# A change to a kernel

A Trainium2 kernel in raw Bass. Each change is traced through the code before it is run; then its result is given, and at the end why.

## The inputs

The reference program's inputs, by name, type and shape:

~~~text
x: float32 [16, 128, 256]
ctx_512: float32 [16, 128, 64]
L0_attn_conv_w: float32 [8192, 1, 4]
L0_attn_w_qkv: float32 [256, 8192]
L0_attn_w_z: float32 [256, 4096]
L0_attn_w_b: float32 [256, 32]
L0_attn_w_a: float32 [256, 32]
L0_attn_w_out: float32 [4096, 256]
L0_attn_dt_bias: float32 [32]
L0_attn_A_log: float32 [32]
L0_attn_norm_w: float32 [128]
L0_ffn_Wr: float32 [256, 7]
L0_ffn_br: float32 [7]
L0_ffn_gate_bias: float32 [7]
L0_ffn_Wup: float32 [7, 256, 256]
L0_ffn_bup: float32 [7, 256]
L0_ffn_Wgate: float32 [7, 256, 256]
L0_ffn_bgate: float32 [7, 256]
L0_ffn_Wdown: float32 [7, 256, 256]
L0_ffn_bdown: float32 [7, 256]
L0_ffn_Wsu: float32 [256, 256]
L0_ffn_bsu: float32 [256]
L0_ffn_Wsg: float32 [256, 256]
L0_ffn_bsg: float32 [256]
L0_ffn_Wsd: float32 [256, 256]
L0_ffn_bsd: float32 [256]
~~~

## The kernel

This version passes the check below. Parts that the changes do not touch are left out, as marked.

~~~python
import concourse.bass as bass
from concourse import mybir
from contextlib import ExitStack
B, S, H = 16, 128, 256
HV, HK = 32, 16
NSTEP = 4 * HK
LAG3, LAG4 = 8, 9
EARLY = 5
SLOTS = 9
RING = 12
NT = NSTEP + LAG4
NEG = -1.0e30
C_ONE, C_NW, C_M2, C_MQ, C_M1, C_PH, C_MH = 0, 1, 2, 3, 7, 9, 13
C_DG, C_NK, C_R2, C_SK, C_NQ, C_SS, C_RR, C_XS = 184, 24, 32, 144, 48, 96, 112, 128
# ... lines 15 to 58 left out
def decoder_layer(nc, x, ctx_kv, conv_w, w_qkv, w_z, w_b, w_a, w_out, dt_bias, a_log, norm_w,
# ... lines 60 to 67 left out
    with st:
# ... lines 69 to 76 left out
        def at(t, off, dims, p0=0, pn=128):
            w = width[t.name]
            return bass.AP(t, p0 * w + off, [[w, pn]] + [list(d) for d in dims])
# ... lines 80 to 82 left out
        def ps(i, off=0, dims=((1, 512),), p0=0, pn=128):
            return at(PS[i], off, dims, p0, pn)
        sem = {k: st.enter_context(nc.semaphore("s_" + k)) for k in SEMS}
# ... lines 86 to 92 left out
        Y = sb("Y", B, H)
# ... lines 94 to 96 left out
        U1 = sb("U1", 8, 32)
# ... lines 98 to 100 left out
        A1 = sb("A1", 2, 4, 128)
        A2 = sb("A2", 2, 4, 128)
        SQ = sb("SQ", 4, 2, 128)
        Q2 = sb("Q2", 4, 128)
# ... lines 105 to 111 left out
        CW = sb("CW", 64, 4)
        IDN = sb("IDN", 128)
        TRI = sb("TRI", 128)
        SM = sb("SM", 208)
# ... lines 116 to 129 left out
        one = at(SM, C_ONE, [[1, 1]])
# ... lines 131 to 149 left out
        with nc.Block() as block:
            @block.sync
            def _(sp):
# ... lines 153 to 163 left out
                def load_kq(hk):
                    if hk:
                        sp.wait_ge(sem["lo_kq"], hk)
                    for i, c in enumerate((HK * 128 + hk * 128, hk * 128)):
                        sp.dma_start(at(WR, W_KQ + i * 128, [[256, 2], [1, 128]]),
                                     w_qkv[:, c:c + 128].rearrange("(k p) n -> p k n", p=128)).then_inc(sem["ld_kq"], 16)
# ... lines 170 to 182 left out
                def load_wo(hk):
                    if hk >= 2:
                        sp.wait_ge(sem["out_mm"], 2 * (4 * (hk - 2) + 3) + 2)
# ... lines 186 to 238 left out
                load_kq(0)
# ... lines 240 to 249 left out
                for n in range(NT):
                    m, k = n - LAG3, n - LAG4
# ... lines 252 to 262 stand in the diff
                    if 0 <= vn < NSTEP:
                        load_ta(vn)
# ... lines 265 to 268 left out
                        load_rows(n + 2)
                    if 0 <= k < NSTEP and k % 4 == 3 and k // 4 + 2 < HK:
# ... lines 271 to 278 stand in the diff
                        sp.wait_ge(sem["kq_mm"], 2 * NSTEP)
                        sp.wait_ge(sem["bp"], 2 * NSTEP)
# ... lines 281 to 303 left out
            def _(pool):
# ... lines 305 to 313 left out
                def scale_wo(hk):
# ... lines 315 to 318 left out
                    pool.tensor_scalar(w, w, at(SM, C_NW, [[1, 1]]), 1.0, ALU.mult, ALU.mult).then_inc(sem["wo_scaled"], 1)
                def decay(n):
                    hk, g = divmod(n, 4)
                    o = (n % 2) * 1024
                    ap3 = at(EB, o, [[512, 2], [128, 4], [1, 128]])
                    pool.wait_ge(ld_rows[n % 2], 32 * (n // 2 + 1))
                    if n == 0:
                        pool.wait_ge(sem["sp"], 12)
                    pool.tensor_tensor(ap3, ap3, at(HJ, 4 * g * 32 + 2 * hk, [[1, 2], [32, 4], [0, 128]]),
                                       ALU.add).then_inc(sem["dec"], 1)
                    ap2 = at(EB, o, [[128, 8], [1, 128]])
                    pool.wait_ge(sem["dec"], 2 * n + 1)
                    pool.affine_select(out=ap2, in_=ap2, compare_op=ALU.is_ge, fill=NEG, base=0, pattern=[[0, 8], [1, 128]],
                                       channel_multiplier=-1).then_inc(sem["dec"], 1)
                def block_keys(b):
                    for hf in range(2):
# ... lines 335 to 340 left out
                        pool.tensor_tensor(at(KB, hf * 2048, [[128, 16], [1, 128]]),
                                           at(X, 512 + (b % 2) * 256 + hf * 128, [[0, 16], [1, 128]]),
                                           q(Q_MK, [[1, 16], [0, 128]]), ALU.mult).then_inc(sem["kb"], 1)
# ... lines 344 to 347 left out
                pool.memset(one, 1.0).then_inc(cst, 1)
                pool.memset(at(SM, C_M2, [[1, 1]]), 1.0).then_inc(cst, 1)
                select(at(SM, C_M2, [[1, 1]]), [[0, 1]], -64, 1, 0.0, ALU.is_ge, 7)
                pool.memset(at(SM, C_PH, [[1, 4]]), 0.5).then_inc(cst, 1)
                pool.memset(at(SM, C_MH, [[1, 8]]), -0.5).then_inc(cst, 1)
                pool.wait_ge(cst, 9)
# ... lines 354 to 359 stand in the diff
                    s1, s3, sv = n < NSTEP, 0 <= m < NSTEP, 0 <= vn < NSTEP
                    if n % 4 == 3 and n + 1 < NSTEP:
                        split_lo("kq", W_KQ, n // 4 + 1)
                    if s1:
# ... lines 364 to 368 left out
                        pool.tensor_tensor(at(Q2, 0, [[1, 512]]), qh, qh, ALU.mult).then_inc(sem["sq"], 1)
# ... lines 370 to 372 left out
                        pool.tensor_tensor(at(SM, C_SK + (n % 8) * 4, [[1, 4]]), at(SM, C_NK, [[1, 4]]),
                                           at(SM, C_PH, [[1, 4]]), ALU.pow).then_inc(sem["sk"], 1)
                    if sv and vn % 4 == 3 and vn + 1 < NSTEP:
# ... lines 376 to 386 stand in the diff
                        scale_wo(1)
                    if s3:
                        xs, rr, szp = at(SM, C_XS, [[1, 8]]), at(SM, C_RR, [[1, 8]]), at(SZ, (m % 2) * 1024, [[128, 8], [1, 128]])
                        xs2 = at(SM, C_XS, [[2, 4], [1, 2]])
                        pool.wait_ge(sem["ss"], m + 1)
                        pool.tensor_scalar(xs, at(SM, C_SS, [[1, 8]]), 1.0 / 128, 1.0, ALU.mult, ALU.mult).then_inc(sem["xs"], 1)
                        pool.wait_ge(sem["xs"], 2 * m + 1)
                        pool.wait_ge(sem["nq"], m + 1)
                        pool.tensor_tensor(xs2, xs2, at(SM, C_NQ + (m % RING) * 4, [[1, 4], [0, 2]]), ALU.add).then_inc(sem["xs"], 1)
                        pool.wait_ge(sem["xs"], 2 * m + 2)
                        pool.tensor_tensor(rr, xs, at(SM, C_MH, [[1, 8]]), ALU.pow).then_inc(sem["rr"], 1)
                        pool.wait_ge(sem["rr"], m + 1)
                        pool.tensor_tensor(szp, szp, at(SM, C_RR, [[1, 8], [0, 128]]), ALU.mult).then_inc(sem["on"], 1)
                    if NSTEP - 4 <= k < NSTEP:
                        g = k % 4
                        pool.wait_ge(sem["ln_v"], g + 1)
                        pool.tensor_tensor(q(Q_RS + 4 * g, [[1, 4]]), q(Q_RS + 4 * g, [[1, 4]]), at(SM, C_MH, [[1, 4]]),
                                           ALU.pow).then_inc(sem["ln_pow"], 1)
                    if m == NSTEP - 2:
# ... lines 406 to 408 left out
                        pool.wait_ge(sem["kq_mm"], 2 * NSTEP)
# ... lines 410 to 423 left out
                for kind, a, i in mixed_steps():
                    if kind == "n":
                        block_keys(a)
                    elif kind == "v" and i == 7:
                        pool.wait_ge(sem["ln0"], 4 * a + 3)
                        pool.tensor_tensor(q(Q_RS2, [[1, 1]]), q(Q_RS2, [[1, 1]]), at(SM, C_MH, [[1, 1]]),
                                           ALU.pow).then_inc(sem["pow0"], 1)
                    elif kind == "f":
                        for b in range(4 * a, 4 * a + 4):
                            rs = q(Q_RS2 + 50 + b % 4, [[1, 1]])
                            pool.wait_ge(sem["ln1"], 4 * b + 3)
                            pool.tensor_tensor(rs, rs, at(SM, C_MH, [[1, 1]]), ALU.pow).then_inc(sem["pow1"], 1)
            @block.scalar
            def _(act):
                def split_hi(name, off, j):
# ... lines 439 to 445 left out
                    act.activation(at(WH, off, [[1, 512]]), at(WR, off, [[1, 512]]), ACT.Copy).then_inc(sem["hi_" + name], 1)
                def kq_tap3(n):
                    back = n - 2 if n < 6 else n - 1
                    if back >= 0:
                        act.wait_ge(sem["kq_mm"], 2 * back + 2)
                    if n == 0:
                        act.wait_ge(sem["ld_small"], 96)
                    for i, tile in enumerate((HK + n // 4, n // 4)):
                        act.wait_ge(sem["kq_proj"], 2 * n + 1 + i)
                        act.activation(at(kq_buf(n), i * 512, [[1, 512]]), ps(i), ACT.Copy,
                                       scale=at(CW, tile * 4 + 3, [[1, 1]])).then_inc(sem["kq_tap3"], 1)
                def decay_exp(n):
                    act.wait_ge(sem["dec"], 2 * n + 2)
                    act.activation(at(EB, (n % 2) * 1024, full), at(EB, (n % 2) * 1024, full), ACT.Exp).then_inc(sem["dec_exp"], 1)
                def x1_T(b):
# ... lines 461 to 463 left out
                    if b == 0:
                        act.wait_ge(sem["inv"], INV_OPS * HK)
                    act.activation(at(X, (b % 2) * 256, [[1, 256]]), ps(4, 0, [[1, 256]]), ACT.Copy,
                                   scale=8.0 ** -0.5).then_inc(sem["x1_T"], 1)
                    if b >= 2:
                        act.wait_ge(sem["kb"], 2 * (b - 1))
                    act.activation(at(X, 512 + (b % 2) * 256, [[1, 256]]), ps(4, 256, [[1, 256]]), ACT.Copy).then_inc(sem["x1_T"], 1)
                for i in range(8):
                    act.wait_ge(sem["x_raw"], i + 1)
                    act.activation(at(XH, i * 512, [[1, 512]]), at(BP, i * 512, [[1, 512]]), ACT.Copy).then_inc(sem["x_hi"], 1)
# ... lines 474 to 479 left out
                act.activation(at(SZ, 1024, full), at(SZ, 1024, full), ACT.Exp, scale=-1.0).then_inc(sem["pre"], 1)
                act.activation(at(SM, C_AL, [[1, 32]]), at(SM, C_AL, [[1, 32]]), ACT.Exp).then_inc(sem["pre"], 1)
                act.wait_ge(sem["sp"], 1)
                act.activation(at(X, 0, full), at(TM, 0, full), ACT.Ln).then_inc(sem["pre"], 1)
                for n in range(NT):
                    m, k = n - LAG3, n - LAG4
                    vn = m + 1
                    s1, s3, s4, sv = n < NSTEP, 0 <= m < NSTEP, 0 <= k < NSTEP, 0 <= vn < NSTEP
                    if n % 4 == 3 and n + 1 < NSTEP:
                        split_hi("kq", W_KQ, n // 4 + 1)
                    if s3:
# ... lines 491 to 495 left out
                    if s1:
                        act.wait_ge(sem["kq_conv"], 6 * n + 6)
                        act.activation(at(kq_buf(n), 0, full), at(kq_buf(n), 0, full), ACT.Silu).then_inc(sem["kq_silu"], 1)
                        if n < EARLY:
                            kq_tap3(n + 1)
                    if s3:
                        act.wait_ge(sem["t64"], m + 1)
                        act.activation(at(TA, 0, [[64, 8], [1, 32]], 32, 32), ps(6, 256, [[1, 256]], 32, 32),
                                       ACT.Copy).then_inc(sem["t64_sb"], 1)
                    if sv:
                        if vn:
                            act.wait_ge(sem["v_tr"], 2 * vn)
                        for i in range(2):
                            act.wait_ge(sem["v_proj"], 2 * vn + 1 + i)
                            act.activation(at(A2, i * 512, [[1, 512]]), ps(i), ACT.Copy,
                                           scale=at(CW, (32 + 2 * (vn // 4) + i) * 4 + 3, [[1, 1]])).then_inc(sem["v_tap3"], 1)
                    if s3:
                        act.wait_ge(sem["u2"], m + 1)
                        act.activation(at(U2, 0, [[1, 512]], 64, 64), ps(7, 0, [[1, 512]], 64, 64), ACT.Copy,
                                       scale=-1.0).then_inc(sem["u2_sb"], 1)
# ... lines 516 to 527 stand in the diff
                        split_hi("z", W_Z, 0)
# ... lines 529 to 541 stand in the diff
                        for i in range(2):
                            act.wait_ge(sem["d_mm"], 2 * m + 1 + i)
                            act.activation(at(DL, i * 512, [[1, 512]]), ps(4 + i), ACT.Copy).then_inc(sem["delta"], 1)
# ... lines 545 to 547 left out
                    if EARLY <= n and n + 1 < NSTEP:
                        kq_tap3(n + 1)
                    if sv:
# ... lines 551 to 553 left out
                        for b in range(4):
                            act.wait_ge(sem["v_tr"], 2 * vn + 1 + b // 2)
                            act.activation(at(VV, b * 256, [[1, 256]]), ps(4 + b // 2, (b % 2) * 256, [[1, 256]]), ACT.Copy,
                                           scale=at(SM, C_SK + (vn % 8) * 4 + b, [[1, 1]])).then_inc(sem["vv"], 1)
                    if s3:
# ... lines 559 to 562 left out
                        for pr in pr8:
                            t = act.activation(at(DL, pr * 128, [[1, 128]]), at(SZ, (m % 2) * 1024 + pr * 128, [[1, 128]]),
                                               ACT.Square, accum_out=at(SM, C_SS + pr, [[1, 1]]))
                        t.then_inc(sem["ss"], 1)
                    if m == NSTEP - 1:
                        act.wait_ge(sem["ld_ctx"], 16)
                        act.wait_ge(sem["o_mm"], 2 * (NSTEP - 7) + 2)
                        for g in range(4):
                            act.activation(at(BP, 8 * g, [[32, 128], [1, 8]]), at(TI, 0, [[8, 128], [1, 8]]),
                                           ACT.Copy).then_inc(sem["ctx_rep"], 1)
                        x1_T(0)
                for kind, a, i in mixed_steps():
# ... lines 575 to 582 left out
                    elif kind == "w" and i % 2:
# ... lines 584 to 586 left out
                        act.activation(at(WT, i * 512, [[1, 512]]), ps(5 + i % 3), ACT.Copy).then_inc(sem["wt_act"], 1)
                    elif kind == "n":
                        x1_T(a)
                    elif kind == "r0":
                        for kt in range(2):
# ... lines 592 to 594 left out
                            act.activation(at(x2_buf(a), kt * 512, [[1, 512]]), ps(2 + kt), ACT.Copy).then_inc(sem["x2_T"], 1)
                    elif kind == "r2":
                        act.wait_ge(sem["route"], 22 * a + 19)
                        act.activation(q(Q_T, [[8, 4], [1, 7]]), q(Q_G, [[8, 4], [1, 7]]), ACT.Exp).then_inc(sem["route_exp"], 1)
                    elif kind == "r3":
# ... lines 600 to 602 left out
                        act.activation(at(U2, 0, [[1, 512]], 0, 8), ps(2, 0, [[1, 512]], 0, 8), ACT.Copy).then_inc(sem["p_T"], 1)
# ... lines 604 to 618 left out
            def _(dve):
                def tap(name, n, buf, tiles, s):
                    for i, tile in enumerate(tiles):
# ... lines 622 to 626 left out
                        dve.scalar_tensor_tensor(acc, ps(i, 0, [[128, 4], [1, 128 - s]]), at(CW, tile * 4 + 3 - s, [[1, 1]]), acc,
                                                 ALU.mult, ALU.add).then_inc(sem[name + "_conv"], 1)
                def kq_tap(n, s):
                    tap("kq", n, kq_buf(n), (HK + n // 4, n // 4), s)
# ... lines 631 to 633 left out
                def inverse(j):
                    dve.wait_ge(sem["ld_xb"], 16 * (j + 1))
                    if j:
# ... lines 637 to 643 stand in the diff
                        nb, blk = 16 // s, 66 * s
                        for it in range(min(nb, s)):
                            if nb <= s:
                                o, xo, to = it * s ** 3, it * blk + s, it * blk
                                dims = ([[s * s, s], [s, s], [1, s]], [[1, s], [0, s], [32, s]], [[0, s], [32, s], [1, s]])
                            else:
                                o, xo, to = it * s * s, s + it, 0
                                dims = ([[s ** 3, nb], [s, s], [1, s]], [[blk, nb], [0, s], [32, s]], [[blk, nb], [32, s], [1, s]])
# ... lines 652 to 663 stand in the diff
                                dims = ([[s * s, s], [s, s], [1, s]], [[1, s], [0, s], [32, s]], [[0, s], [1, s], [s, s]])
                            else:
                                o, xo, to = it * s * s, s * 33 + it, 0
                                dims = ([[s ** 3, nb], [s, s], [1, s]], [[blk, nb], [0, s], [32, s]], [[s * s, nb], [1, s], [s, s]])
# ... lines 668 to 691 stand in the diff
                        dve.tensor_tensor(at(TM, 0, [[16 * kn, 4], [kn, 16], [1, kn]]),
# ... lines 693 to 712 stand in the diff
                        dve.wait_ge(sem["kq_mm"], 2 * NSTEP)
                    for b in range(4 * g, 4 * g + 4):
                        t = dve.bn_stats(q(Q_ST + 6 * b, [[1, 6]]), y_row(b))
# ... lines 716 to 721 left out
                    dve.tensor_scalar(q(Q_RS + 4 * g, [[1, 4]]), q(Q_AG + 8 * g + 1, [[2, 4]]), 1e-5, None,
                                      ALU.add).then_inc(sem["ln_v"], 1)
                def apply_x1(g):
                    dve.wait_ge(sem["ln_pow"], g + 1)
                    for b in range(4 * g, 4 * g + 4):
                        dve.tensor_scalar(y_row(b), y_row(b), q(Q_AG + 2 * b, [[1, 1]]), q(Q_RS + b, [[1, 1]]),
                                          ALU.subtract, ALU.mult).then_inc(sem["x1"], 1)
                def norm_rows(b, stats, aggr, rs, ln, power):
# ... lines 730 to 733 left out
                    dve.tensor_scalar(q(rs, [[1, 1]]), q(aggr + 1, [[1, 1]]), 1e-5, None, ALU.add).then_inc(ln, 1)
                    dve.wait_ge(power, b + 1)
                    dve.tensor_scalar(y_row(b), y_row(b), q(aggr, [[1, 1]]), q(rs, [[1, 1]]), ALU.subtract,
                                      ALU.mult).then_inc(ln, 1)
# ... lines 738 to 750 left out
                for half in range(2):
                    dve.wait_ge(sem["ba_ps"], half + 1)
                    dve.tensor_scalar(at(SZ, half * 512, [[64, 8], [1, 32]]), ps(half, 0, [[64, 8], [1, 32]]), -1.0, None,
                                      ALU.mult).then_inc(sem["ab"], 1)
                    dve.tensor_tensor(at(SZ, half * 512 + 32, [[64, 8], [1, 32]]), ps(half, 32, [[64, 8], [1, 32]]),
                                      at(SM, C_DT, [[0, 8], [1, 32]]), ALU.add).then_inc(sem["ab"], 1)
# ... lines 757 to 759 left out
                dve.tensor_scalar(tm, az, 1.0, None, ALU.add).then_inc(spl, 1)
                dve.wait_ge(pre, 4)
                dve.tensor_scalar(tm, tm, -1.0, None, ALU.add).then_inc(spl, 1)
# ... lines 763 to 765 left out
                dve.tensor_tensor(tm, tm, tiny, ALU.add).then_inc(spl, 1)
                dve.tensor_tensor(lnx, lnx, tiny, ALU.add).then_inc(spl, 1)
# ... lines 768 to 770 left out
                dve.tensor_tensor(az, az, lnx, ALU.mult).then_inc(spl, 1)
                dve.wait_ge(spl, 7)
                dve.tensor_tensor(az, az, tm, ALU.mult).then_inc(spl, 1)
                dve.wait_ge(spl, 8)
                dve.scalar_tensor_tensor(at(SZ, 0, full), at(SZ, 0, full), 0.0, az, ALU.max, ALU.add).then_inc(spl, 1)
                dve.wait_ge(spl, 9)
                dve.scalar_tensor_tensor(at(TM, 0, [[32, 16], [1, 32]]), at(SZ, 32, [[64, 16], [1, 32]]), -1.0,
                                         at(SM, C_AL, [[0, 16], [1, 32]]), ALU.mult, ALU.mult).then_inc(spl, 1)
# ... lines 779 to 781 left out
                dve.scalar_tensor_tensor(at(HJ, 0, [[32, 16], [1, 32]]), at(TM, 512, [[32, 16], [1, 32]]), -1.0,
                                         at(SZ, 0, [[64, 16], [1, 32]]), ALU.mult, ALU.subtract).then_inc(spl, 1)
# ... lines 784 to 786 left out
                for n in range(NT):
                    m, k = n - LAG3, n - LAG4
# ... lines 789 to 835 stand in the diff
                                dve.wait_ge(sem["kq_mm"], 2 * n + 1 + b // 2)
                            dve.scalar_tensor_tensor(at(SQ, b * 256, [[1, 128]]), ps(2 + b // 2, (b % 2) * 256, [[1, 128]]), 1.0, idn,
                                                     ALU.mult, ALU.mult, accum_out=at(SM, C_DG + b, [[1, 1]])).then_inc(sem["dg"], 1)
# ... lines 839 to 841 left out
                        dve.tensor_scalar(at(SM, C_NK, [[1, 4]]), at(SM, C_DG, [[1, 4]]), 1e-6, None, ALU.add).then_inc(sem["nk"], 1)
                        dve.wait_ge(sem["nk"], n + 1)
                        if n:
                            dve.wait_ge(sem["kqs"], 4 * n)
                        dve.reciprocal(at(SM, C_R2, [[1, 4]]), at(SM, C_NK, [[1, 4]])).then_inc(sem["r2"], 1)
                    if s3:
                        dve.wait_ge(sem["tt128"], m + 1)
                        dve.tensor_copy(at(TTF, 64, [[128, 8], [1, 64]], 0, 64),
# ... lines 850 to 856 stand in the diff
                        if n >= SLOTS:
                            dve.wait_ge(sem["o_mm"], 2 * (n - SLOTS) + 2)
                        for v in range(2):
                            dve.tensor_tensor(slot(n, v * 256, [[512, 4], [128, 2], [1, 128]]),
# ... lines 861 to 876 stand in the diff
                            dve.wait_ge(sem["o_mm"], 2 * m + 1 + i)
# ... lines 878 to 885 stand in the diff
                        apply_x1(3)
                    if m == NSTEP - 1:
# ... lines 888 to 894 left out
                def top(f, c):
# ... lines 896 to 900 left out
                    dve.tensor_tensor(r(Q_T), r(Q_T), q(Q_W8, [[0, 4], [1, 7]]), ALU.mult).then_inc(rt, 1)
# ... lines 902 to 906 left out
                    dve.scalar_tensor_tensor(r(Q_BG), r(f), NEG, r(Q_BG), ALU.mult, ALU.add).then_inc(rt, 1)
                for kind, a, i in mixed_steps():
# ... lines 909 to 919 left out
                    elif kind == "v" and i == 7:
# ... lines 921 to 924 left out
                        dve.tensor_tensor(q(Q_XO, [[8, 32], [1, 8]]), ps(4, 0, [[9, 32], [1, 8]]), q(Q_RC, [[1, 32], [0, 8]]),
                                          ALU.mult).then_inc(att, 1)
                        dve.wait_ge(att, 3 * a + 2)
                        dve.tensor_tensor(y_row(a), y_row(a), q(Q_XO, [[1, 256]]), ALU.add).then_inc(att, 1)
                        dve.wait_ge(att, 3 * a + 3)
                        norm_rows(a, Q_ST2, Q_AG2, Q_RS2, sem["ln0"], sem["pow0"])
                    elif kind == "r1":
                        c = 22 * a
                        dve.wait_ge(sem["gate_mm"], a + 1)
                        dve.tensor_tensor(r(Q_G), ps(1, 0, [[8, 4], [1, 7]]), q(Q_BR, [[0, 4], [1, 7]]), ALU.add).then_inc(rt, 1)
                        dve.wait_ge(rt, c + 1)
                        dve.tensor_tensor(r(Q_BG), r(Q_G), q(Q_GB, [[0, 4], [1, 7]]), ALU.add).then_inc(rt, 1)
# ... lines 937 to 941 left out
                        dve.tensor_tensor(r(Q_F1), r(Q_F1), r(Q_F2), ALU.add).then_inc(rt, 1)
                        dve.wait_ge(rt, c + 15)
                        dve.tensor_scalar(r(Q_F1), r(Q_F1), -NEG, NEG, ALU.mult, ALU.add).then_inc(rt, 1)
                        dve.wait_ge(rt, c + 16)
                        dve.tensor_tensor(r(Q_G), r(Q_G), r(Q_F1), ALU.add).then_inc(rt, 1)
# ... lines 947 to 950 left out
                    elif kind == "r2":
                        c = 22 * a + 19
                        dve.wait_ge(sem["route_exp"], a + 1)
                        dve.tensor_reduce(q(Q_S, [[1, 4]]), r(Q_T), AX.X, ALU.add).then_inc(rt, 1)
# ... lines 955 to 957 left out
                        dve.tensor_tensor(r(Q_P + 32 * (a % 2)), r(Q_T), rb(Q_S), ALU.mult).then_inc(rt, 1)
                    elif kind == "r4":
                        for j in range(2):
                            yo = at(Y, (4 * a + 2 * j) * 256, [[1, 512]])
                            dve.wait_ge(sem["bias_mm"], 2 * a + j + 1)
                            dve.wait_ge(sem["x2_T"], 2 * a + 2)
                            dve.tensor_tensor(yo, yo, ps(2 + j), ALU.add).then_inc(sem["y_bias"], 1)
                    elif kind == "g":
                        s_ap = s_buf(a, i * 512, [[1, 512]])
                        dve.wait_ge(sem["g_silu"], 2 * a + i + 1)
                        dve.tensor_tensor(s_ap, s_ap, u_buf(a, i * 512, [[1, 512]]), ALU.mult).then_inc(sem["glu"], 1)
                    elif kind == "d":
# ... lines 970 to 974 left out
                        for b in range(2):
                            yo = y_row(4 * g + 2 * i + b)
                            if e8:
                                dve.wait_ge(sem["y_exp"], 4 * (a - 1) + 2 * i + b + 1)
                            dve.scalar_tensor_tensor(yo, ps(i, b * 256, [[1, 256]]),
                                                     q(Q_P + 32 * (g % 2) + 8 * (2 * i + b) + e8, [[1, 1]]), yo, ALU.mult,
                                                     ALU.add).then_inc(sem["y_exp"], 1)
# ... lines 982 to 986 left out
            def _(pe):
# ... lines 988 to 997 left out
                def kq_proj(n):
# ... lines 999 to 1003 left out
                    for i in range(2):
# ... lines 1005 to 1009 left out
                            pe.wait_ge(sem["ab"], 2 * i + 2)
                            pe.wait_ge(sem["x_lo"], 8)
# ... lines 1012 to 1019 stand in the diff
                    if b >= 2:
                        pe.wait_ge(sem["att"], 3 * (b - 2) + 2)
# ... lines 1022 to 1025 left out
                    for kt in range(2):
                        pe.transpose(ps(4, kt * 128, [[1, 128]]), at(Y, b * 256 + kt * 128, [[1, 128]]), idn)
# ... lines 1028 to 1034 left out
                for kt in range(2):
                    for g in range(4):
                        for b in range(4):
                            t = pe.transpose(ps(kt * 4 + g, b * 128, [[1, 128]]), at(Y, (4 * g + b) * H + kt * 128, [[1, 128]]), idn)
# ... lines 1039 to 1056 left out
                for n in range(NT):
                    m, k = n - LAG3, n - LAG4
                    vn = m + 1
                    s1, s3, s4, sv = n < NSTEP, 0 <= m < NSTEP, 0 <= k < NSTEP, 0 <= vn < NSTEP
                    if s3:
                        hk, g = divmod(m, 4)
                        pe.wait_ge(sem["ld_ta"], 48 * (m + 1))
# ... lines 1064 to 1071 stand in the diff
                                              at(TA, pr * 64, [[1, 32]], r0, 32), start=True, stop=True)
                        t.then_inc(sem["u1"], 1)
                        if g == 0:
                            pe.wait_ge(sem["lo_z"], hk + 1)
                        for i in range(2):
                            pe.wait_ge(sem["vv"], 4 * m + 2 + 2 * i)
                            for b in range(2):
                                for kt in range(2):
                                    xo, w = kt * 2048 + (4 * g + 2 * i + b) * 128, W_Z + kt * 256
                                    t = three(ps(4 + i, b * 256, [[1, 256]]), at(XH, xo, [[1, 128]]), at(XL, xo, [[1, 128]]),
# ... lines 1082 to 1091 stand in the diff
                    if s3:
                        pe.wait_ge(sem["ld_tt"], 64 * (m + 1))
                        pe.wait_ge(sem["u1_sb"], 2 * m + 2)
                        for pr in pr8:
# ... lines 1096 to 1103 stand in the diff
                                t = pe.matmul(ps(6 + i, pr * 32, [[1, 32]], 64 * i, 32), at(U1, pr * 32, [[1, 32]], r0, 32),
                                              at(TTF, pr * 128 + r0, [[1, 32]], r0, 32), start=True, stop=True)
                        t.then_inc(sem["tt64"], 1)
                    if sv:
                        if vn % 4 == 0:
                            pe.wait_ge(sem["lo_v"], vn // 4 + 1)
                        for i in range(2):
                            if s1:
# ... lines 1112 to 1115 left out
                    if s3:
# ... lines 1117 to 1122 left out
                    if s1:
                        buf = kq_buf(n)
                        pe.wait_ge(sem["kq_silu"], n + 1)
# ... lines 1126 to 1131 stand in the diff
                                t.then_inc(sem["kq_mm"], 1)
                    if s3:
                        pe.wait_ge(sem["u2_sb"], m + 1)
# ... lines 1135 to 1138 left out
                    if s4:
                        pe.wait_ge(sem["on"], k + 1)
                        for i in range(2):
                            if s3:
# ... lines 1143 to 1152 left out
                        for i in range(2):
                            pe.wait_ge(sem["on_T"], 2 * k + 1 + i)
                            if s3 and i == 0:
                                pe.wait_ge(sem["u2_sb"], m + 1)
                            elif s3:
# ... lines 1158 to 1164 left out
                            t.then_inc(sem["out_mm"], 1)
                    if s3:
                        pe.wait_ge(sem["tt128_sb"], m + 1)
                        for i in range(2):
                            if s4:
# ... lines 1170 to 1178 left out
                    if n >= EARLY:
                        kq_proj(n + 1)
                    if s3:
                        pe.wait_ge(sem["delta"], 2 * m + 2)
                        for i in range(2):
                            if s4:
                                pe.wait_ge(sem["y_add"], 2 * k + 2 - i)
# ... lines 1186 to 1192 left out
                    if sv:
                        pe.wait_ge(sem["v_silu"], vn + 1)
                        for b in range(4):
                            if b % 2 == 0 and s3:
# ... lines 1197 to 1203 left out
                        pe.wait_ge(sem["kqs"], 4 * NSTEP)
# ... lines 1205 to 1209 left out
                        2: (sem["kqs"], 4 * NSTEP - 2), 3: (sem["bias_T"], 1)}
# ... lines 1211 to 1222 left out
                            pe.wait_ge(sem["y_add"], 2 * NSTEP)
# ... lines 1224 to 1334 left out
~~~

## The check

Each version is built for the chip and then run in the instruction-level simulator with its race detector on. The run must end, and the outputs must be finite and agree with the reference within bounds. A version can fail by a data race, a semaphore race, a deadlock, NaN or inf, wrong values, a read of memory that it has not written, or a refusal by the build. The simulator fills memory that was never written with NaN and refuses most reads of bytes that still belong to an earlier tile. The race detector takes semaphore waits and drains, with what follows from them, as order. Queue order serves between TensorE's matmuls and transposes, except in the row-tile case below; on another engine it does not order a compute instruction's write after an earlier compute instruction's read, whatever the distance. It also counts as data races, when nothing orders them, two engines on one PSUM bank and 32-partition quadrant, reads included; two matmuls from different row tiles of one tiling mode into one bank and quadrant; and two Pool instructions in which different Q7 cores both read or both write the same 16 partitions, the cores being counted from each operand's start partition. A wait on an engine's compute instruction covers its earlier compute instructions. Most reads of SBUF or PSUM bytes last written under another tensor's name are refused, padding included.

## Change 1, to the kernel above

~~~diff
--- before.py
+++ after.py
@@ -252,11 +252,11 @@
                     vn = m + 1
                     if n % 4 == 0 and 4 <= n <= NSTEP:
                         load_x(n // 4 - 1)
-                    if 0 <= m < NSTEP and m % 4 == 3 and m // 4 + 1 < HK:
+                    if 0 <= m < NSTEP and m % 4 == 1 and m // 4 + 1 < HK:
                         load_z(m // 4 + 1)
-                    if n < EARLY and (n + 1) % 4 == 3:
-                        load_kq((n + 1) // 4 + 1)
-                    if 0 <= vn < NSTEP and vn % 4 == 3 and vn // 4 + 1 < HK:
+                    if n % 4 == 1 and n // 4 + 1 < HK:
+                        load_kq(n // 4 + 1)
+                    if 0 <= vn < NSTEP and vn % 4 == 1 and vn // 4 + 1 < HK:
                         load_v(vn // 4 + 1)
                     if 0 <= vn < NSTEP and vn % 4 == 0:
                         store_t(vn // 4)
@@ -271,8 +271,6 @@
                         load_wo(k // 4 + 2)
                     if k == 0:
                         load_wo(1)
-                    if EARLY <= n and n + 1 < NSTEP and (n + 1) % 4 == 3 and n + 2 < NSTEP:
-                        load_kq((n + 1) // 4 + 1)
                     if m == NSTEP - 2:
                         sp.wait_ge(sem["st_t"], 16 * HK)
                         sp.wait_ge(sem["st_tn"], 16 * HK)
@@ -354,6 +352,8 @@
                 split_lo("kq", W_KQ, 0)
                 split_lo("v", W_V, 0)
                 scale_wo(0)
+                decay(0)
+                decay(1)
                 for n in range(NT):
                     m, k = n - LAG3, n - LAG4
                     vn = m + 1
@@ -376,11 +376,10 @@
                         split_lo("v", W_V, vn // 4 + 1)
                     if n == 0:
                         split_lo("z", W_Z, 0)
-                        decay(0)
                     if s3 and m % 4 == 3 and m + 1 < NSTEP:
                         split_lo("z", W_Z, m // 4 + 1)
-                    if n + 1 < NSTEP:
-                        decay(n + 1)
+                    if n + 2 < NSTEP:
+                        decay(n + 2)
                     if 0 <= k < NSTEP and k % 4 == 3 and k // 4 + 2 < HK:
                         scale_wo(k // 4 + 2)
                     if k == 0:
@@ -516,12 +515,6 @@
                     if sv and vn % 4 == 0:
                         act.wait_ge(sem["inv"], INV_OPS * (vn // 4 + 1))
                         act.activation(at(TM, 0, [[1, 32], [32, 32]]), at(TI, 0, [[32, 32], [1, 32]]), ACT.Copy).then_inc(sem["tn"], 1)
-                    if s1:
-                        act.wait_ge(sem["r2"], n + 1)
-                        for b in range(4):
-                            act.wait_ge(sem["kq_mm"], 2 * n + 1 + b // 2)
-                            act.activation(at(SQ, b * 256, [[1, 256]]), ps(2 + b // 2, (b % 2) * 256, [[1, 256]]), ACT.Copy,
-                                           scale=at(SM, C_R2 + b, [[1, 1]])).then_inc(sem["kqs"], 1)
                     if sv and vn % 4 == 3 and vn + 1 < NSTEP:
                         split_hi("v", W_V, vn // 4 + 1)
                     if n == 0:
@@ -529,13 +522,19 @@
                         decay_exp(0)
                     if s3 and m % 4 == 3 and m + 1 < NSTEP:
                         split_hi("z", W_Z, m // 4 + 1)
+                    if n + 1 < NSTEP:
+                        decay_exp(n + 1)
                     if s4:
                         for i in range(2):
                             act.wait_ge(sem["on_tr"], 2 * k + 1 + i)
                             act.wait_ge(sem["o_mm"], 2 * k + 2)
                             act.activation(at(DL, i * 512, [[1, 512]]), ps(4 + i), ACT.Copy).then_inc(sem["on_T"], 1)
-                    if n + 1 < NSTEP:
-                        decay_exp(n + 1)
+                    if s1:
+                        act.wait_ge(sem["r2"], n + 1)
+                        for b in range(4):
+                            act.wait_ge(sem["kq_mm"], 2 * n + 1 + b // 2)
+                            act.activation(at(SQ, b * 256, [[1, 256]]), ps(2 + b // 2, (b % 2) * 256, [[1, 256]]), ACT.Copy,
+                                           scale=at(SM, C_R2 + b, [[1, 1]])).then_inc(sem["kqs"], 1)
                     if s3:
                         if s4:
                             act.wait_ge(sem["out_mm"], 2 * k + 2)
@@ -637,7 +636,7 @@
                         dve.wait_ge(sem["st_t"], 16 * j)
                     dve.tensor_scalar(at(TI, 1, [[66, 16]]), at(X, 1, [[66, 16]]), -1.0, None, ALU.mult).then_inc(inv, 1)
                     done = INV_OPS * j + 1
-                    yield
+                    yield 100
                     if j:
                         dve.wait_ge(sem["st_tn"], 16 * j)
                     for s in (2, 4, 8):
@@ -652,12 +651,12 @@
                             dve.wait_ge(inv, done)
                             dve.tensor_tensor(at(TM, o, dims[0]), at(X, xo, dims[1]), at(TI, to, dims[2]), ALU.mult).then_inc(inv, 1)
                             done += 1
-                            yield
+                            yield 100 + nb * s * s * s // min(nb, s)
                         dve.wait_ge(inv, done)
                         dve.tensor_reduce(at(UT, 0, [[1, nb * s * s]]), at(TM, 0, [[s, nb * s * s], [1, s]]), AX.X, ALU.add,
                                           negate=False).then_inc(inv, 1)
                         done += 1
-                        yield
+                        yield 100 + nb * s * s * s
                         for it in range(min(nb, s)):
                             if nb <= s:
                                 o, xo, to = it * s ** 3, it * blk + s * 33, it * s * s
@@ -668,24 +667,24 @@
                             dve.wait_ge(inv, done)
                             dve.tensor_tensor(at(TM, o, dims[0]), at(TI, xo, dims[1]), at(UT, to, dims[2]), ALU.mult).then_inc(inv, 1)
                             done += 1
-                            yield
+                            yield 100 + nb * s * s * s // min(nb, s)
                         dve.wait_ge(inv, done)
                         dve.tensor_reduce(at(TI, s, [[blk, nb], [1, s], [32, s]]), at(TM, 0, [[s, nb * s * s], [1, s]]),
                                           AX.X, ALU.add, negate=True).then_inc(inv, 1)
                         done += 1
-                        yield
+                        yield 100 + nb * s * s * s
                     for q4 in range(4):
                         k0, kn = 4 * q4, 16 - 4 * q4
                         dve.wait_ge(inv, done)
                         dve.tensor_tensor(at(TM, 0, [[16 * kn, 4], [kn, 16], [1, kn]]), at(X, k0 * 32 + 16, [[0, 4], [1, 16], [32, kn]]),
                                           at(TI, k0 * 32 + k0, [[32, 4], [0, 16], [1, kn]]), ALU.mult).then_inc(inv, 1)
                         done += 1
-                        yield
+                        yield 100 + 64 * kn
                         dve.wait_ge(inv, done)
                         dve.tensor_reduce(at(UT, k0, [[1, 4], [16, 16]]), at(TM, 0, [[kn, 64], [1, kn]]), AX.X,
                                           ALU.add).then_inc(inv, 1)
                         done += 1
-                        yield
+                        yield 100 + 64 * kn
                     for q4 in range(4):
                         i0, kn = 4 * q4, 4 * q4 + 4
                         dve.wait_ge(inv, done)
@@ -693,20 +692,22 @@
                                           at(TI, 16 * 32 + 16 + i0, [[1, 4], [0, 16], [32, kn]]),
                                           at(UT, 0, [[0, 4], [1, 16], [16, kn]]), ALU.mult).then_inc(inv, 1)
                         done += 1
-                        yield
+                        yield 100 + 64 * kn
                         dve.wait_ge(inv, done)
                         dve.tensor_reduce(at(TI, 16 + i0, [[1, 4], [32, 16]]), at(TM, 0, [[kn, 64], [1, kn]]), AX.X,
                                           ALU.add, negate=True).then_inc(inv, 1)
                         done += 1
-                        yield
+                        yield 100 + 64 * kn
                 under_way = []
-                def pump(count):
-                    while count and under_way:
-                        said = next(under_way[0], "over")
-                        if said == "over":
+                spare = 0.0
+                def pump(room):
+                    nonlocal spare
+                    spare = min(spare, 0.0) + room * rate
+                    while spare > 0 and under_way:
+                        cost = next(under_way[0], 0)
+                        if cost == 0:
                             under_way.pop(0)
-                        else:
-                            count -= 1
+                        spare -= cost
                 def norm_x1(g):
                     dve.wait_ge(sem["y_add"], 2 * (NSTEP - 4 + g) + 2)
                     if g == 0:
@@ -789,47 +790,42 @@
                     vn = m + 1
                     s1, s3, s4, sv = n < NSTEP, 0 <= m < NSTEP, 0 <= k < NSTEP, 0 <= vn < NSTEP
                     rate = 1 if s1 else 2
+                    if s3:
+                        dve.wait_ge(sem["u1"], m + 1)
+                        for i in range(2):
+                            dve.tensor_scalar(at(U1, 0, [[1, 256]], 32 + 64 * i, 32), ps(6 + i, 0, [[1, 256]], 32 + 64 * i, 32),
+                                              -1.0, None, ALU.mult).then_inc(sem["u1_sb"], 1)
                     if s1 and (n > EARLY or n == 0):
                         kq_tap(n, 2)
-                        pump(rate)
-                    if s3:
-                        dve.wait_ge(sem["u1"], m + 1)
-                        for i in range(2):
-                            dve.tensor_scalar(at(U1, 0, [[1, 256]], 32 + 64 * i, 32), ps(6 + i, 0, [[1, 256]], 32 + 64 * i, 32),
-                                              -1.0, None, ALU.mult).then_inc(sem["u1_sb"], 1)
+                        pump(500)
                     if s1:
                         if n > EARLY or n == 0:
                             kq_tap(n, 3)
-                            pump(rate)
                         if n < EARLY:
                             for s in (1, 2, 3):
                                 kq_tap(n + 1, s)
-                                pump(rate)
                     if 1 <= n <= NSTEP:
                         dve.wait_ge(sem["nq_mm"], n)
-                        dve.tensor_scalar(at(SM, C_NQ + ((n - 1) % RING) * 4, [[1, 4]]), ps(7, 256, [[1, 4]]), 1e-6, 128e-6, ALU.add,
+                        dve.tensor_scalar(at(SM, C_NQ + ((n - 1) % RING) * 4, [[1, 4]]), ps(3, 0, [[1, 4]]), 1e-6, 128e-6, ALU.add,
                                           ALU.mult).then_inc(sem["nq"], 1)
-                    pump(3 * rate)
+                    pump(2000)
                     if s3:
                         dve.wait_ge(sem["tt64"], m + 1)
                         for i in range(2):
                             dve.tensor_copy(at(TTF, 32 + 64 * i, [[128, 8], [1, 32]], 64 * i, 32),
                                             ps(6 + i, 0, [[32, 8], [1, 32]], 64 * i, 32)).then_inc(sem["tt64_sb"], 1)
                     if n % 4 == 3:
-                        pump(1000)
+                        pump(50000)
                     if n % 4 == 0 and 4 <= n <= NSTEP:
                         under_way.append(inverse(n // 4 - 1))
-                    pump(rate)
+                    pump(800)
                     if s3:
                         if k > NSTEP - 4:
                             apply_x1(k % 4 - 1)
                     if sv:
                         v_tap(vn, 1)
-                        pump(rate)
                     if sv:
                         v_tap(vn, 2)
-                        pump(rate)
-                    pump(rate)
                     if s1:
                         for b in range(4):
                             if b % 2 == 0:
@@ -850,7 +846,15 @@
                                         ps(6, 0, [[64, 8], [1, 64]], 0, 64)).then_inc(sem["tt128_sb"], 1)
                     if sv:
                         v_tap(vn, 3)
-                        pump(rate)
+                    if k == NSTEP - 1:
+                        apply_x1(2)
+                    if s4:
+                        for i in range(2):
+                            yo = at(Y, (4 * (k % 4) + 2 * i) * 256, [[1, 512]])
+                            dve.wait_ge(sem["out_mm"], 2 * k + 1 + i)
+                            if k >= 4:
+                                dve.wait_ge(sem["y_add"], 2 * (k - 4) + 1 + i)
+                            dve.tensor_tensor(yo, yo, ps(7 - i), ALU.add).then_inc(sem["y_add"], 1)
                     if s1:
                         dve.wait_ge(sem["kqs"], 4 * n + 4)
                         dve.wait_ge(sem["dec_exp"], n + 1)
@@ -861,16 +865,7 @@
                                               at(SQ, 0, [[256, 4], [128, 2], [1, 128]]),
                                               at(EB, (n % 2) * 1024 + v * 512, [[128, 4], [0, 2], [1, 128]]),
                                               ALU.mult).then_inc(sem["bp"], 1)
-                    if k == NSTEP - 1:
-                        apply_x1(2)
-                    if s4:
-                        for i in range(2):
-                            yo = at(Y, (4 * (k % 4) + 2 * i) * 256, [[1, 512]])
-                            dve.wait_ge(sem["out_mm"], 2 * k + 1 + i)
-                            if k >= 4:
-                                dve.wait_ge(sem["y_add"], 2 * (k - 4) + 1 + i)
-                            dve.tensor_tensor(yo, yo, ps(7 - i), ALU.add).then_inc(sem["y_add"], 1)
-                            pump(2 * rate)
+                    pump(1500)
                     if s3:
                         dve.wait_ge(sem["z_silu"], 2 * m + 2)
                         for i in range(2):
@@ -878,8 +873,6 @@
                             dve.tensor_tensor(z_half(m, i), z_half(m, i), ps(6 + i), ALU.mult).then_inc(sem["og"], 1)
                     if EARLY <= n and n + 1 < NSTEP:
                         kq_tap(n + 1, 1)
-                        pump(rate)
-                    pump(2 * rate)
                     if NSTEP - 4 <= k < NSTEP:
                         norm_x1(k % 4)
                     if k == NSTEP - 1:
@@ -1012,8 +1005,9 @@
                         proj(i, W_KQ + 128 * i, n % 4).then_inc(sem["kq_proj"], 1)
                 def q_norms(n):
                     pe.wait_ge(sem["sq"], n + 1)
+                    pe.wait_ge(sem["kqs"], 4 * n + 4)
                     for b in range(4):
-                        t = pe.matmul(ps(7, 256 + b, [[1, 1]]), at(Q2, b * 128, [[1, 128]]), one, start=True, stop=True)
+                        t = pe.matmul(ps(3, b, [[1, 1]]), at(Q2, b * 128, [[1, 128]]), one, start=True, stop=True)
                     t.then_inc(sem["nq_mm"], 1)
                 def x1_tr(b):
                     pe.wait_ge(sem["x1"], b + 1)
@@ -1064,8 +1058,6 @@
                         for i in range(2):
                             if m:
                                 pe.wait_ge(sem["og"], 2 * m - 1 + i)
-                            else:
-                                pe.wait_ge(sem["nq"], n - 1)
                             r0 = 64 * i
                             for pr in pr8:
                                 t = pe.matmul(ps(6 + i, pr * 32, [[1, 32]], r0 + 32, 32), slot(m, pr * 256 + r0 + 32, [[1, 32]], r0, 32),
@@ -1082,10 +1074,8 @@
                                               at(WH, w, [[1, 256]]), at(WL, w, [[1, 256]]), kt)
                             t.then_inc(sem["z_mm"], 1)
                             if i == 0 and n <= NSTEP:
-                                pe.wait_ge(sem["u1_sb"], 2 * m + 2)
                                 q_norms(n - 1)
                     elif 1 <= n <= NSTEP:
-                        pe.wait_ge(sem["nq"], n - 1)
                         q_norms(n - 1)
                     if n < EARLY:
                         kq_proj(n + 1)
@@ -1096,8 +1086,6 @@
                             t = pe.matmul(ps(6, 256 + pr * 32, [[1, 32]], 32, 32), at(TTF, pr * 128 + 32, [[1, 32]], 32, 32),
                                           at(U1, pr * 32, [[1, 32]], 32, 32), start=True, stop=True)
                         t.then_inc(sem["t64"], 1)
-                        if n <= NSTEP:
-                            pe.wait_ge(sem["nq"], n)
                         for i in range(2):
                             r0 = 32 + 64 * i
                             for pr in pr8:
@@ -1126,6 +1114,8 @@
                         for b in range(4):
                             if n and b % 2 == 0:
                                 pe.wait_ge(sem["kqs"], 4 * (n - 1) + 2 + b)
+                            if n and b == 2:
+                                pe.wait_ge(sem["nq"], n)
                             t = pe.matmul(ps(2 + b // 2, (b % 2) * 256, [[1, 256]]), at(buf, b * 128, [[1, 128]]),
                                           at(buf, b * 128, [[512, 2], [1, 128]]), start=True, stop=True)
                             if b % 2:
~~~

### Trace

1. Hunks in order.
- SP: `load_z`, `load_kq`, `load_v` move to residue 1 of their groups (WR regions, `ld_*`/`lo_*`).
- Pool: `decay(0)` and `decay(1)` go before the loop, and `decay(n + 2)` replaces `decay(n + 1)` (EB, HJ, `dec`).
- ACT: `kqs` copies (banks 2/3 to SQ) go after `on_T`; `decay_exp(n + 1)` goes before `on_T`.
- DVE: `inverse` yields costs and `pump` spends room (TI, TM, UT).
- DVE: `u1_sb` goes before the tap; `nq` reads `ps(3, 0)`; `y_add` goes before `bp`.
- PE: `q_norms` writes bank 3 and waits for `kqs`; several `nq` waits and one `u1_sb` wait go; `kq_mm` at b == 2 gains an `nq` wait.

2. SP loads. `load_kq(1)` is issued at n=1 and waits `lo_kq >= 1`, which the pre-loop `split_lo("kq", W_KQ, 0)` gives. At n=5, `load_kq(2)` needs 2, given in Pool trip 3. At n=57, `load_kq(15)` needs 15, given in trip 55. The z and v splits likewise precede by two steps (m=3 then 5, vn=3 then 5). No cycle appears. The bodies of `load_z` and `load_v` are left out.

3. Bank 3. In trip n, `q_norms(n-1)` waits `kqs >= 4n`, so ACT has finished reading banks 2/3 of step n-1. ACT had waited for `r2`, which covers the DVE diagonal reads. DVE then reads `ps(3, 0)`, and PE overwrites bank 3 at b == 2 only after `nq >= n`. At n=64 no `kq_mm` follows. Later PE work sits behind `tt128_sb`, whose DVE instruction comes after `nq` 64. The tail writer of bank 3 is left out. Columns 0..3 with start=True clear no open group.

4. Removed PE waits. At n=8, m=0, `u1` reads slot 0 with no `og` wait. PE waited `nq >= 7` in trip 7, a DVE instruction after `bp(0)`, so slot 0 is ordered. Bank 7 no longer holds norms. `t64` and `tt64` still follow `pe.wait_ge(sem["u1_sb"], 2 * m + 2)`.

5. Possible deadlock around `kqs`. ACT trip n waits `dec >= 2n + 4`, given by Pool in trip n-1, then `on_tr(k)`, which needs `on` k+1, also from Pool trip n-1. DVE reaches `r2` n+1 needing, of `kqs`, only `kqs >= 4n`, and it reaches `y_add(k)` without `kqs(n)`. PE `out_mm(k)` needs `on_T` and `tt128_sb`, both ahead of `kqs(n)`. With n=5, the PE chain is `q_norms(4)` on `kqs >= 20`, made by ACT in trip 4. It closes without a cycle on the printed lines.

6. SQ after `y_add` moves. Does `dg(n)` overwrite SQ with `bp(n-1)` unordered? For n=6 and later, `kq_tap(n, 1)` follows `bp(n-1)`, and PE waits on that tap through `kq_silu`, hence before `kq_mm(n)`. For n=1..4, the taps of n+1 accumulate on themselves after `bp(n-1)`; their waits stand in left-out lines. At n=5 the inverse runs in `pump(1500)` and `pump(2000)`, and its `inv` waits cover `bp(4)`. ACT overwrites SQ only after `r2`.

7. Pump arithmetic. Costs are 100, then 856 for s=2, 2024 for s=4, 4696 for s=8, and 2 x 5920 for the last parts: about 19.5 thousand. `pump(50000)` at n%4==3 drains that before ACT waits `inv`. No yield is 0; `nonlocal spare` and `rate` both resolve. `inverse(15)` enters at n=64 and drains at n=67. `st_tn` is waited before TM is written.

8. The `decay` move. EB parity: `decay(n + 2)` waits `ld_rows[n % 2]`, fed by `load_rows(n + 2)`, whose guard is left out. Pool order gives `dec` 4 before the loop, enough for ACT `decay_exp(0)` and `decay_exp(1)`.

9. What else did the `dec` wait order? The old Pool trip n did its `qh` squaring (`sq`) first and `decay(n + 1)` afterwards. ACT in trip n waited `act.wait_ge(sem["dec"], 2 * n + 2)` with argument n+1, and later ran `kq_tap3(n + 1)`. That wait therefore covered Pool's read of `qh` for step n. Now `dec` 2n+4 is produced in Pool trip n-1, before `sq(n)`, so this cover is gone.

10. Does `kq_tap3(n + 1)` write those bytes? `back = n - 2 if n < 6 else n - 1`: for argument 6, back is 5, so from there one buffer is reused each step. The i=1 write goes to `at(kq_buf(n), i * 512, [[1, 512]])`, the q half (tile n // 4). Pool writes `Q2` from `tensor_tensor(..., qh, qh, ALU.mult)`. The definition of `qh` is left out, but Q2 feeds `q_norms`, so it is the q half of the current buffer.

11. Other covers for n=5: ACT wants to overwrite the q half of step 5.
- `kq_mm >= 12`: PE waited `kq_silu` 6, `kqs` and `nq >= 5`. The latter follows `sq >= 5`, the squaring of step 4 only.
- `kq_proj >= 13`: issued at the end of PE trip 5; `q_norms(5)`, the waiter for `sq >= 6`, is in PE trip 6.
- `r2 >= 6`: DVE's NK write needs at most the previous Pool read of NK, since `sk(5)` itself consumes this NK.
- `on_tr` for larger n rests on `on` k+1, from Pool trip n-1.
- `split_lo` at n%4==3 precedes the squaring.

12. Steps n < EARLY escape: `kq_proj(n + 1)` follows `q_norms(n-1)`, which waits `sq >= n`, and two buffers alternate. A middle trip, n=30: ACT writes step 31's tap over q of step 30, with Pool only known to have passed trip 29. The last is n=62. The `kq_proj` waits at lines 999 to 1003 are left out; nothing printed closes this.

13. Weighing. The moves of bank 3, `y_add` and `kqs` hold on the printed lines. The fault met first is Pool's read of the q half in step 5 against ACT's `kq_tap3(6)` write of the same SBUF bytes, unordered since `decay` went ahead by a trip. A race detector that off TensorE takes only waits and drains, with what follows from them, as order should report it even where timing is kind. The forecast is a data race.

Verdict before the run: it fails with a data race (chance of passing: 17 in 100).

### Result

The version failed with a data race.

~~~text
RaceCondition: Single-core race (core 0)
WRITE(A1) without proper synchronization with prior op READ(A1) which is Pool instruction #48, but this WRITE is only synchronized with Pool instructions through #47.
Prior Instruction I-1709 :  PL TensorTensor wait:S[s_nq_mm]>=6 out=[dt.float32@Q2_set:[[512, 128], [1, 512]]] in=[dt.float32@A1_set+512:[[1024, 128], [1, 512]], dt.float32@A1_set+512:[[1024, 128], [1, 512]]] op=AluOpType.mult  update:S[s_sq]++1
Current Instruction I-3436 : ACT Activation wait:S[s_kq_proj]>=16 out=[dt.float32@A1_set+512:[[1024, 128], [1, 512]]] in=[dt.float32@ps1_set:[[512, 128], [1, 512]], 0, dt.float32@CW_set+7:[[256, 128], [1, 1]], 0] func=ActivationFunctionType.Copy  update:S[s_kq_tap3]++1
~~~

## Trying a fix

Steps 9 to 11 found it, only a trip early: `nq_mm >= 6` is Pool's squaring of step 6, and `kq_proj >= 16` is ACT's `kq_tap3(7)` with i=1, both on A1+512. ACT needs a wait on `sq` for the step overwritten.

~~~diff
--- before.py
+++ after.py
@@ -448,4 +448,5 @@
                     if back >= 0:
                         act.wait_ge(sem["kq_mm"], 2 * back + 2)
+                        act.wait_ge(sem["sq"], back + 1)
                     if n == 0:
                         act.wait_ge(sem["ld_small"], 96)
~~~

`sq` rises once per step, so `back + 1` covers the squaring of the step whose buffer is reused; for `kq_tap3(7)` that is 7. No new cycle appears: the kernel before the change had ACT wait in the same trip for a `decay` that followed this squaring on Pool, and `q_norms(n - 1)` needs only `kqs` of the trip before. The remaining risk is a second race that the first hid, behind left-out waits such as those around `sk` and NK. Chance of passing: 72 in 100.

The patched version passed the check.

The patched version passed, so the run bears out the `sq` wait; it was not run on a chip. The patch cures the fault and gives up little more than the unordered overlap: at `kq_tap3(6)`, where `back` is 5, it may wait for one squaring more than the buffers need. The try takes "Pool's squaring of step 6" from `nq_mm >= 6`, a guess at left-out lines. That no cycle appears also rests on Pool's waits before the squaring, in left-out lines 364 to 368; the run settles it for the simulator. In the try, "`q_norms(n - 1)` needs only `kqs`" is false: it also waits `sq >= n`, given in the Pool trip before.

## Why change 1 failed

By the check's rule, a wait on an engine's compute instruction covers its earlier compute instructions. In the passing kernel Pool squared first and then ran `decay(n + 1)`, so ACT's `dec` wait in the same trip protected the read; no printed wait of ACT named `sq`.

A chip could be harmed too: the Trainium skill's architecture page says engines run in parallel and only semaphores order them. A late Pool would square the next step's data and spoil the q norms. Whether chip timing reaches that was not run.

The trace in hindsight. The forecast of a data race was right. Step 9 decided it: `decay` had carried the order for the `qh` read, and the move took it away. Step 12's middle trip has the right shape.

Step 13 is false in its pair: "Pool's read of the q half in step 5 against ACT's `kq_tap3(6)`". The reported write is one step later. The kernel's steps 5 and 6 likely use different buffers, though the definition of `kq_buf` is left out. Steps 10 and 11 of the trace take from `back` that they share one, so they are likely false for `kq_tap3(6)` and hold from `kq_tap3(7)` on.

Step 10 also inferred `qh`; the message confirms it, A1 at offset 512. Step 7 is false where it says that `inverse(15)` drains at n=67: with `rate` 2 the pumps of trips 64 to 66 have room for 21,800 against 19,516, so it is spent in trip 66, which does no harm. Steps 2, 3, 5, 6, 8, 11 and 12 lean partly on left-out lines; in step 5 the wait of `out_mm` for `tt128_sb` is not printed. The patched version keeps the bank 3, `kqs` and `y_add` moves, which settles those doubts for the simulator.

To carry over. When an instruction is moved ahead of others on its engine's queue, list the instructions that a wait on its semaphore used to cover and no longer does. Check that every later access on another engine that conflicts with their reads or writes is still ordered after them in some other way.
